# A change to a kernel

A Trainium2 kernel in raw Bass. Each change is traced through the code before it is run; then its result is given, and at the end why.

## The inputs

From the reference program:

~~~python
kernel_name = 'mk_dlrm_tower_d1_rec_r8_d8b130'
~~~

The reference program's inputs, by name, type and shape:

~~~text
dense_ctx: float32 [1024, 16]
ids: int32 [1024, 24]
tbl_0: float32 [125000, 16]
tbl_1: float32 [1250, 16]
tbl_2: float32 [1000, 16]
tbl_3: float32 [1000, 16]
tbl_4: float32 [1000, 16]
tbl_5: float32 [125000, 16]
tbl_6: float32 [12500, 16]
tbl_7: float32 [1250, 16]
tbl_8: float32 [1250, 16]
tbl_9: float32 [1000, 16]
tbl_10: float32 [125000, 16]
tbl_11: float32 [12500, 16]
tbl_12: float32 [125000, 16]
tbl_13: float32 [1000, 16]
tbl_14: float32 [12500, 16]
tbl_15: float32 [1000, 16]
tbl_16: float32 [1250, 16]
tbl_17: float32 [1000, 16]
tbl_18: float32 [125000, 16]
tbl_19: float32 [1250, 16]
tbl_20: float32 [1000, 16]
tbl_21: float32 [1000, 16]
tbl_22: float32 [1250, 16]
tbl_23: float32 [1250, 16]
W_top1: float32 [208, 512]
b_top1: float32 [512]
W_top2: float32 [512, 256]
b_top2: float32 [256]
W_top3: float32 [256, 1]
L0_rec_W0: float32 [576, 64]
L0_rec_W1: float32 [1536, 64]
L0_rec_W2: float32 [1536, 64]
~~~

## The kernel

This version passes the check below.

~~~python
from contextlib import ExitStack
import concourse.bass as bass
from concourse import mybir
F32 = mybir.dt.float32
ALU = mybir.AluOpType
ACT = mybir.ActivationFunctionType
AX = mybir.AxisListType
BATCH, F, D, H, DENSE = 1024, 24, 16, 64, 16
M1, M2 = 512, 256
TILE_ROWS = 128
TILES = BATCH // TILE_ROWS
UNITS = 2 * TILES
W = 4
GROUPS = UNITS // W
ROWS_U = TILE_ROWS // 2
COLS = ROWS_U * D
HALF = COLS // 2
RB = 8
PAUSE = 768
KB = HALF // 128
FR, HR = 8, 16
NI, NJ = F // FR, H // HR
NP2 = NI * NJ
J3 = F // 2 + 1
ROWS_Q = KB * RB
GQ = W * ROWS_Q
GROWS = 2 * GQ
QUARTERS = 4
ZR = 5
AS = 3
WARM = (40, 16, 16, 4)
BURST = 3
PER_SLOT = NI + NP2
def x1_at(u):
    return NP2 // 2 if u < 2 else 0
def made_x1(u, i):
    return i + 1 if u == 0 else NI + PER_SLOT * (u - 1) + x1_at(u - 1) + i + 1
def made_x2(u, n):
    return NI + PER_SLOT * u + (NI if u + 1 < UNITS and n >= x1_at(u) else 0) + n + 1
def made_b(u, j):
    return j + 1 if u == 0 else NJ + u
def uses(u):
    return u // 2 + 1
def cin_tower(nc, dense_t, ids, tables, w0a, w0b, w1, w2, wt1, bt1, wt2, bt2, wt3, ident, mask, pick, out):
    x0_dram = nc.dram_tensor("x0_scratch", [TILES, F, 2 * COLS], F32, kind="Internal").ap()
    ctx = ExitStack()
    with ctx:
        def sb(name, shape, dt=F32):
            return ctx.enter_context(nc.sbuf_tensor(name, shape, dt))
        def bank(name, banks=1):
            return ctx.enter_context(nc.psum_tensor(name, [128, 512 * banks], F32))
        def sem(name):
            return ctx.enter_context(nc.semaphore(name))
        ids_sb = sb("ids_sb", [128, TILES * F], mybir.dt.int32)
        id_sb = sb("id_sb", [128, 128])
        mask_sb = sb("mask_sb", [128, RB])
        pick_sb = sb("pick_sb", [128, NJ, 128])
        first_sb = sb("first_sb", [128, RB])
        pause_sb = sb("pause_sb", [128, PAUSE])
        w0_sb = sb("w0_sb", [128, NI, H])
        w0m_sb = sb("w0m_sb", [128, NI, H])
        w0s_sb = sb("w0s_sb", [128, NI, H])
        w1_sb = sb("w1_sb", [128, NI, NJ, H])
        w2_sb = sb("w2_sb", [128, F // 2, H])
        wt1a_sb = sb("wt1a_sb", [H + DENSE, M1])
        wt1b_sb = sb("wt1b_sb", [2 * H, M1])
        wt2_sb = sb("wt2_sb", [128, M1 // 128, M2])
        wt3_sb = sb("wt3_sb", [128, M2 // 128])
        bt1_sb = sb("bt1_sb", [128, M1 // 128])
        bt2_sb = sb("bt2_sb", [128, M2 // 128])
        x0_rows = [sb(f"x0_rows{p}", [128, F * D]) for p in range(2)]
        x0_quarters = [sb(f"x0_quarters{e}", [128, COLS // QUARTERS]) for e in range(2)]
        A = [[sb(f"A{a}{i}", [128, COLS]) for i in range(NI)] for a in range(AS)]
        C = [[sb(f"C{e}{i}", [128, COLS]) for i in range(NI)] for e in range(2)]
        B_sb = [sb(f"B_sb{k}", [128, COLS]) for k in range(NJ - 1)]
        Z = [sb(f"Z{r}", [128, COLS]) for r in range(ZR)]
        x1_sb = [sb(f"x1_sb{e}", [128, HALF]) for e in range(2)]
        x2_sb = sb("x2_sb", [128, HALF])
        x2_rows = sb("x2_rows", [128, KB, 128])
        x0_diag = [sb(f"x0_diag{e}", [128, 2 * KB, 2 * J3, RB]) for e in range(2)]
        G = sb("G", [128, J3, GROWS])
        z1_q = sb("z1_q", [128, BATCH // 2])
        dense_y = sb("dense_y", [2 * DENSE + 1, BATCH])
        dense_sb, y_sb = dense_y[0:DENSE, :], dense_y[2 * DENSE:2 * DENSE + 1, :]
        z1_dense = sb("z1_dense", [H + DENSE, GROWS])
        z23 = sb("z23", [128, GROWS])
        h1 = [sb(f"h1_{m}", [128, GROWS]) for m in range(M1 // 128)]
        h2 = [sb(f"h2_{m}", [128, GROWS]) for m in range(M2 // 128)]
        ps_b = [bank(f"ps_b{e}", 2) for e in range(2)]
        ps_x2, ps_x1, ps_tower = bank("ps_x2"), bank("ps_x1"), bank("ps_tower")
        ps_turn = bank("ps_turn")
        ids_in = sem("ids_in")
        gathered_part = [sem(f"gathered_part{i}") for i in range(NI)]
        gathered = [sem(f"gathered{p}") for p in range(2)]
        part_stored = [sem(f"part_stored{i}") for i in range(NI)]
        x0_stored = [sem(f"x0_stored{p}") for p in range(2)]
        ident_in, mask_in, pick_in, w0_in, w1_in, tower_in = (sem(n) for n in (
            "ident_in", "mask_in", "pick_in", "w0_in", "w1_in", "tower_in"))
        A_in = [[sem(f"A_in{a}{i}") for i in range(NI)] for a in range(AS)]
        C_in = [[sem(f"C_in{e}{i}") for i in range(NI - 1)] for e in range(2)]
        c2_in = sem("c2_in")
        b_in = [sem(f"b_in{k}") for k in range(NJ - 1)]
        quarters_in = [sem(f"quarters_in{e}") for e in range(2)]
        y_stored = sem("y_stored")
        paused = sem("paused")
        z_used, b_made, x2_turned, x0_turned, g_summed = (sem(n) for n in (
            "z_used", "b_made", "x2_turned", "x0_turned", "g_summed"))
        z3_summed, h1_summed, h2_summed, y_summed = (sem(n) for n in (
            "z3_summed", "h1_summed", "h2_summed", "y_summed"))
        c_copied, b_copied = sem("c_copied"), sem("b_copied")
        x1_copied, x2_copied, x2r_copied, diag_ready, g_copied = (sem(n) for n in (
            "x1_copied", "x2_copied", "x2r_copied", "diag_ready", "g_copied"))
        z12_ready, z3_ready, h1_ready, h2_ready, y_ready = (sem(n) for n in (
            "z12_ready", "z3_ready", "h1_ready", "h2_ready", "y_ready"))
        z_ready, z1_ready, w0_ready, diag_fixed = (sem(n) for n in ("z_ready", "z1_ready", "w0_ready", "diag_fixed"))
        PARTS = ((0, GQ - ROWS_Q), (GQ - ROWS_Q, GQ))
        def of_part(rows, part):
            a, b = PARTS[part]
            return rows.rearrange("p (q c) -> p q c", q=2)[:, :, a:b]
        def h1_bank(m):
            return ps_b[m // 2][:, 512 * (m % 2):512 * (m % 2) + GROWS]
        def h2_bank(m):
            return (ps_x2, ps_turn)[m]
        def after(engine, semaphore, count):
            if count > 0:
                engine.wait_ge(semaphore, count)
        def wait_stored(engine, t):
            if t == 0:
                for i in range(NI):
                    engine.wait_ge(part_stored[i], 16)
            else:
                engine.wait_ge(x0_stored[t % 2], 16 * ((t + 1) // 2))
        block = ctx.enter_context(nc.Block())
        @block.gpsimd
        def _(pool):
            pool.wait_ge(ids_in, 16)
            def gather(t, f, landed):
                pool.indirect_dma_start(
                    out=x0_rows[t % 2][:, f * D:(f + 1) * D], out_offset=None, in_=tables[f],
                    in_offset=bass.IndirectOffsetOnAxis(ap=ids_sb[:, t * F + f:t * F + f + 1], axis=0),
                ).then_inc(landed, 16)
            for f in range(F):
                gather(0, f, gathered_part[f // FR])
            pool.wait_ge(part_stored[NI - 1], 16)
            for t in range(1, TILES):
                if t >= 2:
                    wait_stored(pool, t - 2)
                for f in range(F):
                    if f % BURST == 0:
                        pool.memset(pause_sb[:, :], 0.0).then_inc(paused, 1)
                        pool.wait_ge(paused, (F * (t - 1) + f) // BURST + 1)
                    after(pool, z_ready, PER_SLOT * (2 * t - 5) + 2 * PER_SLOT * f // F)
                    gather(t, f, gathered[t % 2])
        @block.sync
        def _(sp):
            sp.dma_start(ids_sb[:, :], ids).then_inc(ids_in, 16)
            sp.dma_start(id_sb[:, :], ident).then_inc(ident_in, 16)
            sp.dma_start(mask_sb[:, :], mask).then_inc(mask_in, 16)
            sp.dma_start(w0_sb[:, :, :], w0a).then_inc(w0_in, 16)
            sp.dma_start(w0m_sb[:, :, :], w0b).then_inc(w0_in, 16)
            sp.dma_start(pick_sb[:, :, :], pick).then_inc(pick_in, 16)
            sp.dma_start(w1_sb[:, :, :, :], w1).then_inc(w1_in, 16)
            def store_rows(t, fs, stored):
                v = x0_dram[t:t + 1, fs, :].rearrange("t f (b d) -> (t b) f d", d=D)
                src = x0_rows[t % 2][:, D * fs.start:D * fs.stop].rearrange("p (f d) -> p f d", d=D)
                sp.dma_start(v, src).then_inc(stored, 16)
            def store_tile(t):
                sp.wait_ge(gathered[t % 2], 16 * F * ((t + 1) // 2))
                store_rows(t, slice(0, F), x0_stored[t % 2])
            def rows_of(u, at, n):
                e = u % 2
                return x0_dram[u // 2:u // 2 + 1, at:at + n, COLS * e:COLS * (e + 1)]
            def load_a(u, i):
                sp.dma_start(A[u % AS][i][:, :], rows_of(u, FR * i, FR).to_broadcast([HR, FR, COLS]))\
                    .then_inc(A_in[u % AS][i], 16)
            def load_c(u, i):
                src = rows_of(u, FR * i, HR).rearrange("t f c -> (t f) c").unsqueeze(1)
                sp.dma_start(C[u % 2][i][:, :], src.to_broadcast([HR, FR, COLS])).then_inc(C_in[u % 2][i], 16)
            def load_c2_half(i):
                half = C[0][NI - 1][64:128, :] if i == 0 else C[0][NI - 1][0:64, :]
                src = rows_of(0, FR * i, FR).rearrange("t f c -> (t f) c").unsqueeze(1)
                sp.dma_start(half, src.to_broadcast([FR, FR, COLS])).then_inc(c2_in, 16)
            def load_b(u, k):
                j = k + 1
                if k == 0:
                    sp.wait_ge(x1_copied, u + 1)
                if u > 1:
                    sp.wait_ge(b_copied, (NJ - 1) * (u - 2) + k + 1)
                for q in range(2):
                    src = x1_sb[u % 2][H * q + j:H * (q + 1):NJ, :].unsqueeze(1)
                    sp.dma_start(B_sb[k][:, HALF * q:HALF * (q + 1)], src.to_broadcast([HR, FR, HALF]))\
                        .then_inc(b_in[k], 16)
            def load_quarters(u):
                src = rows_of(u, 0, F).rearrange("t f (h c) -> (t f) h c", h=QUARTERS)
                sp.dma_start(x0_quarters[u % 2][0:QUARTERS * F, :], src).then_inc(quarters_in[u % 2], 16)
            for i in range(NI):
                sp.wait_ge(gathered_part[i], 16 * FR)
                store_rows(0, slice(FR * i, FR * (i + 1)), part_stored[i])
                sp.wait_ge(part_stored[i], 16)
                if i > 0:
                    load_c(0, i - 1)
                load_a(0, i)
                if i != 1:
                    load_c2_half(i)
            for i in range(NI):
                load_a(1, i)
            for i in range(NI - 1):
                load_c(1, i)
            load_quarters(0)
            load_quarters(1)
            for u in range(2, UNITS):
                if u == 2:
                    for k in range(NJ - 1):
                        load_b(u - 1, k)
                    store_tile(1)
                if u % 2 == 0:
                    wait_stored(sp, u // 2)
                sp.wait_ge(z_ready, made_x1(u - 2, NI - 1))
                for i in range(NI - 1):
                    load_c(u, i)
                for i in range(NI):
                    if u >= AS:
                        sp.wait_ge(z_ready, made_x2(u - AS, NP2 - NI + i))
                    load_a(u, i)
                if u > 2:
                    for k in range(NJ - 1):
                        load_b(u - 1, k)
                if u % 2 == 1 and u + 1 < UNITS:
                    store_tile((u + 1) // 2)
                sp.wait_ge(x0_turned, u - 1)
                load_quarters(u)
                if u == W - 1:
                    for dst, src in ((w2_sb[:, :, :], w2), (wt1a_sb[:, :], wt1[0]), (wt1b_sb[:, :], wt1[1]),
                                     (wt2_sb[:, :, :], wt2), (wt3_sb[:, :], wt3), (bt1_sb[:, :], bt1),
                                     (bt2_sb[:, :], bt2), (dense_sb[:, :], dense_t)):
                        sp.dma_start(dst, src).then_inc(tower_in, 16)
            for k in range(NJ - 1):
                load_b(UNITS - 1, k)
            sp.wait_ge(y_ready, GROUPS)
            sp.dma_start(out, y_sb[:, :]).then_inc(y_stored, 16)
            sp.wait_ge(y_stored, 16)
        @block.vector
        def _(dve):
            dve.wait_ge(mask_in, 16)
            for e in range(2):
                for k in range(2 * KB):
                    nc.vector.tensor_copy(x0_diag[e][:, k, F, :], mask_sb[:, :])
                last = nc.vector.memset(x0_diag[e][:, :, F + 1, :], 0.0)
                nc.vector.memset(x0_quarters[e][QUARTERS * F:128, :], 0.0)
            last.then_inc(diag_fixed, 1)
            dve.wait_ge(w0_in, 32)
            nc.vector.tensor_tensor(w0s_sb[:, :, :], w0_sb[:, :, :], w0m_sb[:, :, :], ALU.add)\
                .then_inc(w0_ready, 1)
            def cross1(u, i):
                s = made_x1(u, i) - 1
                dve.wait_ge(A_in[u % AS][i], 16 * (u // AS + 1))
                if i < NI - 1:
                    dve.wait_ge(C_in[u % 2][i], 16 * uses(u))
                elif u == 0:
                    dve.wait_ge(c2_in, 32)
                else:
                    dve.wait_ge(c_copied, 2 * u)
                after(dve, z_used, s - ZR + 1)
                nc.vector.tensor_tensor(Z[s % ZR][:, :], A[u % AS][i][:, :], C[u % 2][i][:, :], ALU.mult).then_inc(z_ready, 1)
            def cross2(u, n):
                s, j, i = made_x2(u, n) - 1, n // NI, n % NI
                if i == 0:
                    if u == 0 or j == 0:
                        dve.wait_ge(b_made, made_b(u, j))
                    else:
                        dve.wait_ge(b_copied, (NJ - 1) * (u - 1) + j)
                after(dve, z_used, s - ZR + 1)
                nc.vector.tensor_tensor(Z[s % ZR][:, :], A[u % AS][i][:, :], ps_b[j % 2][:, :], ALU.mult)\
                    .then_inc(z_ready, 1)
            def sum_x1(u):
                dve.wait_ge(x1_copied, u + 1)
                nc.vector.tensor_reduce(
                    z1_q[:, u * ROWS_Q:(u + 1) * ROWS_Q],
                    x1_sb[u % 2][:, :].rearrange("p (b d) -> p b d", d=D), AX.X, ALU.add)\
                    .then_inc(z1_ready, 1)
            for i in range(NI):
                cross1(0, i)
            sum_x1(0)
            for u in range(UNITS):
                for n in range(NP2):
                    if n == x1_at(u) and u + 1 < UNITS:
                        for i in range(NI):
                            cross1(u + 1, i)
                    cross2(u, n)
                    if n == x1_at(u) + 4 and u + 1 < UNITS:
                        sum_x1(u + 1)
        def mm(out, lhsT, rhs, start=True, stop=True):
            return nc.tensor.matmul(out, lhsT, rhs, start=start, stop=stop)
        @block.tensor
        def _(pe):
            def keep_warm(n):
                for _ in range(n):
                    nc.tensor.transpose(ps_tower[:, 0:128], id_sb[:, :], id_sb[:, :])
            def cross1(u, i):
                s = made_x1(u, i) - 1
                if i == 0:
                    after(pe, x1_copied, u)
                pe.wait_ge(z_ready, s + 1)
                for q in range(2):
                    m = mm(ps_x1[H * q:H * (q + 1), :], w0s_sb[:, i, :], Z[s % ZR][:, HALF * q:HALF * (q + 1)],
                           i == 0, i == NI - 1)
                m.then_inc(z_used, 1)
            def make_b(u, j):
                if j == 0:
                    pe.wait_ge(x1_copied, u + 1)
                if j >= 2:
                    pe.wait_ge(z_ready, made_x2(u, NI * (j - 2) + NI - 1))
                elif u > 0:
                    pe.wait_ge(z_ready, made_x2(u - 1, NI * (j + 2) + NI - 1))
                for q in range(2):
                    m = mm(ps_b[j % 2][:, HALF * q:HALF * (q + 1)], pick_sb[H * q:H * (q + 1), j, :],
                           x1_sb[u % 2][H * q:H * (q + 1), :])
                m.then_inc(b_made, 1)
            def cross2(u, n):
                s, j, i = made_x2(u, n) - 1, n // NI, n % NI
                if n == 0:
                    after(pe, x2_copied, u)
                pe.wait_ge(z_ready, s + 1)
                for q in range(2):
                    m = mm(ps_x2[H * q:H * (q + 1), :], w1_sb[:, i, j, :], Z[s % ZR][:, HALF * q:HALF * (q + 1)],
                           n == 0, n == NP2 - 1)
                m.then_inc(z_used, 1)
            def turn_x2(u):
                pe.wait_ge(x2_copied, u + 1)
                pe.wait_ge(diag_ready, u + 1)
                for k in range(KB):
                    last = nc.tensor.transpose(ps_turn[:, 128 * k:128 * (k + 1)],
                                               x2_sb[:, 128 * k:128 * (k + 1)], id_sb[:, :])
                last.then_inc(x2_turned, 1)
            def turn_x0(u):
                pe.wait_ge(quarters_in[u % 2], 16 * uses(u))
                after(pe, g_copied, 2 * u)
                for k in range(2):
                    last = nc.tensor.transpose(ps_turn[:, 128 * k:128 * (k + 1)],
                                               x0_quarters[u % 2][:, 128 * k:128 * (k + 1)], id_sb[:, :])
                last.then_inc(x0_turned, 1)
            def sum_g(u, q, bank=ps_turn):
                if q == 0:
                    pe.wait_ge(x2r_copied, u + 1)
                elif bank is ps_turn:
                    pe.wait_ge(g_copied, 2 * u + 1)
                for k in range(KB):
                    for par in range(2):
                        last = mm(bank[H * par:H * (par + 1), J3 * RB * k:J3 * RB * (k + 1)],
                                  x2_rows[:, k, H * q:H * (q + 1)],
                                  x0_diag[u % 2][:, KB * q + k, par:2 * J3:2, :])
                last.then_inc(g_summed, 1)
            def sum_z3(g, js=range(F // 2)):
                if js[0] == 0:
                    pe.wait_ge(g_copied, 2 * W * (g + 1))
                    after(pe, y_ready, g)
                for j in js:
                    for q in range(2):
                        last = mm(ps_tower[H * (1 - q):H * (2 - q), 0:GQ], w2_sb[:, j, :],
                                  G[:, j, GQ * q:GQ * (q + 1)], j == 0, j == F // 2 - 1)
                if js[-1] == F // 2 - 1:
                    last.then_inc(z3_summed, 1)
            def sum_h1(g, m, banks=(ps_tower,)):
                if m == 0:
                    pe.wait_ge(z12_ready, 4 * (g + 1))
                    pe.wait_ge(z3_ready, 2 * (g + 1))
                if m >= len(banks):
                    pe.wait_ge(h1_ready, M1 // 128 * g + m + 1 - len(banks))
                ps = banks[m % len(banks)]
                for k, (weights, rows) in enumerate(((wt1a_sb, z1_dense), (wt1b_sb, z23))):
                    for e in range(2):
                        at = 128 * m + 64 * e
                        last = mm(ps[64 * e:64 * (e + 1), 0:GROWS], weights[:, at:at + 64], rows[:, :], k == 0, k == 1)
                last.then_inc(h1_summed, 1)
            def sum_h2(g, m, banks=(ps_tower,)):
                pe.wait_ge(h1_ready, M1 // 128 * (g + 1))
                if m >= len(banks):
                    pe.wait_ge(h2_ready, M2 // 128 * g + m + 1 - len(banks))
                for k in range(M1 // 128):
                    for e in range(2):
                        at = 128 * m + 64 * e
                        last = mm(banks[m % len(banks)][64 * e:64 * (e + 1), 0:GROWS], wt2_sb[:, k, at:at + 64],
                                  h1[k][:, :], k == 0, k == M1 // 128 - 1)
                last.then_inc(h2_summed, 1)
            def sum_y(g, parts=M2 // 128):
                pe.wait_ge(h2_ready, M2 // 128 * g + parts)
                for k in range(M2 // 128):
                    last = mm(ps_tower[0:1, 0:GROWS], wt3_sb[:, k:k + 1], h2[k][:, :], k == 0, k == M2 // 128 - 1)
                last.then_inc(y_summed, 1)
            def last_z3(part, bank, js):
                g, (a, b) = GROUPS - 1, PARTS[part]
                if js[0] == 0:
                    pe.wait_ge(g_copied, 2 * (W * g + b // ROWS_Q))
                    after(pe, y_ready, g)
                for j in js:
                    for q in range(2):
                        last = mm(bank[H * (1 - q):H * (2 - q), a:b], w2_sb[:, j, :],
                                  G[:, j, GQ * q + a:GQ * q + b], j == 0, j == F // 2 - 1)
                if js[-1] == F // 2 - 1:
                    last.then_inc(z3_summed, 1)
            def last_h1(part, m, bank):
                g = GROUPS - 1
                if m == 0:
                    pe.wait_ge(z12_ready, 4 * g + 4 + part)
                    pe.wait_ge(z3_ready, 2 * (g + part + 1))
                if part == 1:
                    pe.wait_ge(h1_ready, M1 // 128 * g + m + 1)
                for k, (weights, rows) in enumerate(((wt1a_sb, z1_dense), (wt1b_sb, z23))):
                    for e in range(2):
                        at = 128 * m + 64 * e
                        last = mm(of_part(bank[64 * e:64 * (e + 1), 0:GROWS], part), weights[:, at:at + 64],
                                  of_part(rows[:, :], part), k == 0, k == 1)
                last.then_inc(h1_summed, 1)
            def last_h2(part, m, bank):
                g = GROUPS - 1
                if part == 1:
                    pe.wait_ge(h2_ready, M2 // 128 * g + m + 1)
                for k in range(M1 // 128):
                    if m == 0:
                        pe.wait_ge(h1_ready, M1 // 128 * (g + part) + k + 1)
                    for e in range(2):
                        at = 128 * m + 64 * e
                        last = mm(of_part(bank[64 * e:64 * (e + 1), 0:GROWS], part), wt2_sb[:, k, at:at + 64],
                                  of_part(h1[k][:, :], part), k == 0, k == M1 // 128 - 1)
                last.then_inc(h2_summed, 1)
            def tower(g, w, n):
                if w == 0 and n in (8, 9, 10):
                    at = 4 * (n - 8)
                    sum_z3(g, range(at, at + F // 6))
                if w == 1 and n in (1, 5, 8):
                    sum_h1(g, (1, 5, 8).index(n))
                if (w, n) == (2, 1):
                    sum_h1(g, 3)
                if (w, n) == (2, 8):
                    sum_h2(g, 0)
                if (w, n) == (3, 1):
                    sum_h2(g, 1)
                if (w, n) == (3, 8):
                    sum_y(g)
            def slot(u):
                g, w = u // W, u % W
                if u == W:
                    pe.wait_ge(tower_in, 16 * 8)
                for n in range(NP2):
                    if n == x1_at(u) and u + 1 < UNITS:
                        for i in range(NI):
                            cross1(u + 1, i)
                    if n == 0 and u > 1:
                        turn_x2(u - 1)
                    cross2(u, n)
                    if n == 0 and u == 1:
                        turn_x2(u - 1)
                    if n in (2, 5) and u == 0:
                        make_b(u, n // NI + 2)
                    if u > 0 and n in (2, 4):
                        sum_g(u - 1, n // 2 - 1)
                    if n == 7:
                        turn_x0(u)
                        if u + 1 < UNITS:
                            make_b(u + 1, 0)
                    if g > 0:
                        tower(g - 1, w, n)
            pe.wait_ge(ident_in, 16)
            pe.wait_ge(part_stored[1], 16)
            keep_warm(WARM[0])
            pe.wait_ge(w0_ready, 1)
            for i in range(NI):
                cross1(0, i)
                keep_warm(WARM[1 + i])
            pe.wait_ge(pick_in, 16)
            make_b(0, 0)
            make_b(0, 1)
            pe.wait_ge(w1_in, 16)
            pe.wait_ge(diag_fixed, 1)
            for u in range(UNITS):
                slot(u)
            last_z3(0, ps_tower, range(F // 4))
            turn_x2(UNITS - 1)
            last_z3(0, ps_tower, range(F // 4, F // 2))
            sum_g(UNITS - 1, 0)
            sum_g(UNITS - 1, 1, ps_x1)
            last_h1(0, 0, h1_bank(0))
            last_z3(1, ps_tower, range(F // 2))
            for m in range(1, M1 // 128):
                last_h1(0, m, h1_bank(m))
            for m in range(M1 // 128):
                last_h1(1, m, h1_bank(m))
            pe.wait_ge(g_copied, 2 * UNITS)
            for part in range(2):
                for m in range(M2 // 128):
                    last_h2(part, m, h2_bank(m))
            sum_y(GROUPS - 1, 2 * M2 // 128)
        @block.scalar
        def _(act):
            def copy_x1(u):
                act.wait_ge(z_used, made_x1(u, NI - 1))
                if u >= 2:
                    act.wait_ge(b_made, made_b(u - 2, NJ - 1))
                    act.wait_ge(z1_ready, u - 1)
                nc.scalar.copy(x1_sb[u % 2][:, :], ps_x1[:, :]).then_inc(x1_copied, 1)
            def copy_c(u):
                for i in range(NI - 1):
                    act.wait_ge(C_in[u % 2][i], 16 * uses(u))
                if u >= 2:
                    act.wait_ge(z_ready, made_x1(u - 2, NI - 1))
                c = C[u % 2]
                nc.scalar.copy(c[NI - 1][0:64, :], c[1][64:128, :]).then_inc(c_copied, 1)
                nc.scalar.copy(c[NI - 1][64:128, :], c[0][0:64, :]).then_inc(c_copied, 1)
            def copy_b(u, k):
                act.wait_ge(b_in[k], 32 * u)
                if k > 0:
                    act.wait_ge(z_ready, made_x2(u, NI * k - 1))
                else:
                    act.wait_ge(z_ready, made_x2(u - 1, NP2 - 1))
                nc.scalar.copy(ps_b[(k + 1) % 2][:, :], B_sb[k][:, :]).then_inc(b_copied, 1)
            def copy_x2(u):
                act.wait_ge(z_used, made_x2(u, NP2 - 1))
                after(act, x2_turned, u)
                nc.scalar.copy(x2_sb[:, :], ps_x2[:, :]).then_inc(x2_copied, 1)
            def copy_x2_rows(u):
                act.wait_ge(x2_turned, u + 1)
                after(act, g_summed, 2 * u)
                nc.scalar.copy(x2_rows[:, :, :].rearrange("p k n -> p (k n)"), ps_turn[:, :])\
                    .then_inc(x2r_copied, 1)
            def spread_x0(u):
                act.wait_ge(x0_turned, u + 1)
                after(act, g_summed, 2 * (u - 1))
                for b in range(RB):
                    last = nc.scalar.activation(
                        x0_diag[u % 2][:, :, 0:F, b].rearrange("p (h k) f -> p k h f", k=2),
                        ps_turn[:, 0:256].rearrange("p (k f h) -> p k h f", k=2, h=QUARTERS)[:, :, :, 0:F],
                        ACT.Copy, scale=mask_sb[:, b:b + 1])
                last.then_inc(diag_ready, 1)
            def copy_g(u, q, bank=ps_turn):
                g, w = u // W, u % W
                act.wait_ge(g_summed, 2 * u + q + 1)
                if w == 0 and q == 0:
                    after(act, z3_summed, g)
                    after(act, z12_ready, 4 * g)
                at = GQ * q + ROWS_Q * w
                nc.scalar.copy(
                    G[:, :, at:at + ROWS_Q].rearrange("p j (k b) -> p k j b", b=RB),
                    bank[:, 0:KB * J3 * RB].rearrange("p (k j b) -> p k j b", k=KB, j=J3))\
                    .then_inc(g_copied, 1)
            def copy_z12(g):
                act.wait_ge(z1_ready, W * (g + 1))
                act.wait_ge(g_copied, 2 * W * (g + 1))
                after(act, h1_summed, M1 // 128 * g)
                for q in range(2):
                    nc.scalar.copy(z1_dense[0:H, GQ * q:GQ * (q + 1)],
                                   z1_q[H * q:H * (q + 1), GQ * g:GQ * (g + 1)]).then_inc(z12_ready, 1)
                nc.scalar.copy(z1_dense[H:H + DENSE, :], dense_sb[:, GROWS * g:GROWS * (g + 1)])\
                    .then_inc(z12_ready, 1)
                nc.scalar.copy(z23[0:H, :], G[0:H, J3 - 1, :]).then_inc(z12_ready, 1)
            def copy_z3(g):
                act.wait_ge(z3_summed, g + 1)
                for q in range(2):
                    nc.scalar.copy(z23[H:2 * H, GQ * q:GQ * (q + 1)], ps_tower[H * (1 - q):H * (2 - q), 0:GQ])\
                        .then_inc(z3_ready, 1)
            def relu_h1(g, m, banks=(ps_tower,)):
                act.wait_ge(h1_summed, M1 // 128 * g + m + 1)
                if m == 0:
                    after(act, h2_summed, M2 // 128 * g)
                nc.scalar.activation(h1[m][:, :], banks[m % len(banks)][:, 0:GROWS], ACT.Relu, bias=bt1_sb[:, m:m + 1])\
                    .then_inc(h1_ready, 1)
            def relu_h2(g, m, banks=(ps_tower,)):
                act.wait_ge(h2_summed, M2 // 128 * g + m + 1)
                if m == 0:
                    after(act, y_summed, g)
                nc.scalar.activation(h2[m][:, :], banks[m % len(banks)][:, 0:GROWS], ACT.Relu, bias=bt2_sb[:, m:m + 1])\
                    .then_inc(h2_ready, 1)
            def last_z1():
                g = GROUPS - 1
                act.wait_ge(z1_ready, UNITS)
                act.wait_ge(h1_summed, M1 // 128 * g)
                for q in range(2):
                    nc.scalar.copy(z1_dense[0:H, GQ * q:GQ * (q + 1)],
                                   z1_q[H * q:H * (q + 1), GQ * g:GQ * (g + 1)]).then_inc(z12_ready, 1)
                nc.scalar.copy(z1_dense[H:H + DENSE, :], dense_sb[:, GROWS * g:GROWS * (g + 1)])\
                    .then_inc(z12_ready, 1)
            def last_z2(part):
                act.wait_ge(g_copied, 2 * (UNITS - 1 + part))
                nc.scalar.copy(of_part(z23[0:H, :], part), of_part(G[0:H, J3 - 1, :], part)).then_inc(z12_ready, 1)
            def last_copy_z3(part, bank):
                a, b = PARTS[part]
                act.wait_ge(z3_summed, GROUPS + part)
                for q in range(2):
                    nc.scalar.copy(z23[H:2 * H, GQ * q + a:GQ * q + b], bank[H * (1 - q):H * (2 - q), a:b])\
                        .then_inc(z3_ready, 1)
            def last_relu_h1(part, m):
                g = GROUPS - 1
                act.wait_ge(h1_summed, M1 // 128 * (g + part) + m + 1)
                if part == 0 and m == 0:
                    act.wait_ge(h2_summed, M2 // 128 * g)
                nc.scalar.activation(of_part(h1[m][:, :], part), of_part(h1_bank(m), part), ACT.Relu,
                                     bias=bt1_sb[:, m:m + 1]).then_inc(h1_ready, 1)
            def last_relu_h2(part, m):
                g = GROUPS - 1
                act.wait_ge(h2_summed, M2 // 128 * (g + part) + m + 1)
                if part == 0 and m == 0:
                    act.wait_ge(y_summed, g)
                nc.scalar.activation(of_part(h2[m][:, :], part), of_part(h2_bank(m)[:, 0:GROWS], part), ACT.Relu,
                                     bias=bt2_sb[:, m:m + 1]).then_inc(h2_ready, 1)
            def copy_y(g):
                act.wait_ge(y_summed, g + 1)
                nc.scalar.copy(y_sb[:, GROWS * g:GROWS * (g + 1)], ps_tower[0:1, 0:GROWS]).then_inc(y_ready, 1)
            def slot(u):
                g, w = u // W, u % W
                if u == W:
                    act.wait_ge(tower_in, 16 * 8)
                towers = g > 0
                if u > 0:
                    copy_x2(u - 1)
                if 2 <= u < UNITS - 1:
                    copy_x1(u + 1)
                if u > 0:
                    copy_x2_rows(u - 1)
                    copy_b(u, 1)
                if towers and w == 1:
                    relu_h1(g - 1, 0)
                if towers and w == 2:
                    relu_h1(g - 1, 3)
                if towers and w == 3:
                    relu_h2(g - 1, 1)
                if u > 0:
                    copy_g(u - 1, 0)
                    copy_b(u, 2)
                    copy_g(u - 1, 1)
                if u == 1:
                    copy_c(2)
                if u < 2:
                    copy_x1(u + 1)
                elif u + 2 < UNITS:
                    copy_c(u + 2)
                if towers and w == 0:
                    copy_z12(g - 1)
                if towers and w == 1:
                    relu_h1(g - 1, 1)
                spread_x0(u)
                if towers and w == 0:
                    copy_z3(g - 1)
                if towers and w == 1:
                    relu_h1(g - 1, 2)
                if towers and w == 2:
                    relu_h2(g - 1, 0)
                if towers and w == 3:
                    copy_y(g - 1)
                if u + 1 < UNITS:
                    copy_b(u + 1, 0)
                if u == 1:
                    copy_c(3)
            act.wait_ge(mask_in, 16)
            nc.scalar.copy(first_sb[:, :], mask_sb[:, :])
            copy_x1(0)
            copy_c(1)
            for u in range(UNITS):
                slot(u)
            last_z1()
            last_z2(0)
            copy_x2(UNITS - 1)
            copy_x2_rows(UNITS - 1)
            last_copy_z3(0, ps_tower)
            copy_g(UNITS - 1, 0)
            copy_g(UNITS - 1, 1, ps_x1)
            last_z2(1)
            last_relu_h1(0, 0)
            last_copy_z3(1, ps_tower)
            for m in range(1, M1 // 128):
                last_relu_h1(0, m)
            for m in range(M1 // 128):
                last_relu_h1(1, m)
            for part in range(2):
                for m in range(M2 // 128):
                    last_relu_h2(part, m)
            copy_y(GROUPS - 1)
def kernel(**inputs):
    import numpy as np
    import concourse.bacc as bacc
    from concourse import mybir as mb
    from concourse.bass_utils import run_bass_kernel_spmd
    a = {k: np.asarray(v) for k, v in inputs.items()}
    w0 = a["L0_rec_W0"].reshape(F, F, H)
    w0a = np.zeros((HR, FR, NI, H), w0.dtype)
    w0b = np.zeros((HR, FR, NI, H), w0.dtype)
    for i in range(NI):
        for g in range(HR):
            w0a[g, :, i] = w0[FR * i:FR * (i + 1), (FR * i + g) % F]
            if g >= FR:
                w0b[g, :, i] = w0[(FR * i + g) % F, FR * i:FR * (i + 1)]
    w1 = a["L0_rec_W1"].reshape(NI, FR, HR, NJ, H).transpose(2, 1, 0, 3, 4)
    w2 = a["L0_rec_W2"].reshape(F // 2, 128, H).transpose(1, 0, 2)
    wt1 = a["W_top1"]
    pick = np.tile(np.repeat(np.eye(H, dtype=np.float32).reshape(H, HR, NJ).transpose(0, 2, 1), FR, axis=2), (2, 1, 1))
    arrays = {
        "dense_t": a["dense_ctx"].reshape(GROUPS, W, 2, ROWS_Q, DENSE).transpose(4, 0, 2, 1, 3).reshape(DENSE, BATCH),
        "ids": a["ids"].reshape(TILES, 128, F).transpose(1, 0, 2).reshape(128, TILES * F),
        "w0a": w0a.reshape(128, NI, H),
        "w0b": w0b.reshape(128, NI, H),
        "w1": w1.reshape(128, NI, NJ, H),
        "w2": w2,
        "wt1_z1_dense": np.concatenate([wt1[0:H], wt1[3 * H:]], axis=0),
        "wt1_z2_z3": wt1[H:3 * H],
        "bt1": a["b_top1"].reshape(M1 // 128, 128).transpose(1, 0),
        "wt2": a["W_top2"].reshape(M1 // 128, 128, M2).transpose(1, 0, 2),
        "bt2": a["b_top2"].reshape(M2 // 128, 128).transpose(1, 0),
        "wt3": a["W_top3"].reshape(M2 // 128, 128).transpose(1, 0),
        "ident": np.eye(128, dtype=np.float32),
        "mask": np.repeat(np.eye(RB, dtype=np.float32), 128 // RB, axis=0),
        "pick": pick,
    }
    for f in range(F):
        arrays[f"tbl_{f}"] = a[f"tbl_{f}"]
    nc = bacc.Bacc("TRN2", target_bir_lowering=False, num_devices=1)
    arrays = {k: np.ascontiguousarray(v) for k, v in arrays.items()}
    ap = {k: nc.dram_tensor(k, v.shape, mb.dt.from_np(v.dtype), kind="ExternalInput").ap()
          for k, v in arrays.items()}
    out = nc.dram_tensor("y", (1, BATCH), F32, kind="ExternalOutput").ap()
    cin_tower(nc, ap["dense_t"], ap["ids"], [ap[f"tbl_{f}"] for f in range(F)], ap["w0a"], ap["w0b"],
              ap["w1"], ap["w2"], (ap["wt1_z1_dense"], ap["wt1_z2_z3"]), ap["bt1"], ap["wt2"], ap["bt2"],
              ap["wt3"], ap["ident"], ap["mask"], ap["pick"], out)
    y = run_bass_kernel_spmd(nc, [arrays], core_ids=[0]).results[0]["y"]
    return y.reshape(GROUPS, 2, W, ROWS_Q).transpose(0, 2, 1, 3).reshape(BATCH, 1)
~~~

## The check

Each version is built for the chip and then run in the instruction-level simulator with its race detector on. The run must end, and the outputs must be finite and agree with the reference within bounds. A version can fail by a data race, a semaphore race, a deadlock, NaN or inf, wrong values, a read of memory that it has not written, or a refusal by the build. The simulator fills memory that was never written with NaN and refuses most reads of bytes that still belong to an earlier tile.

## Change 1, to the kernel above

~~~diff
--- before.py
+++ after.py
@@ -107,7 +107,8 @@
             "z_used", "b_made", "x2_turned", "x0_turned", "g_summed"))
         z3_summed, h1_summed, h2_summed, y_summed = (sem(n) for n in (
             "z3_summed", "h1_summed", "h2_summed", "y_summed"))
-        c_copied, b_copied = sem("c_copied"), sem("b_copied")
+        c_copied = sem("c_copied")
+        b_copied = sem("b_copied")
         x1_copied, x2_copied, x2r_copied, diag_ready, g_copied = (sem(n) for n in (
             "x1_copied", "x2_copied", "x2r_copied", "diag_ready", "g_copied"))
         z12_ready, z3_ready, h1_ready, h2_ready, y_ready = (sem(n) for n in (
@@ -142,15 +143,34 @@
             for f in range(F):
                 gather(0, f, gathered_part[f // FR])
             pool.wait_ge(part_stored[NI - 1], 16)
+            def copy_c(u, half):
+                c = C[u % 2]
+                if half == 0:
+                    for i in range(NI - 1):
+                        pool.wait_ge(C_in[u % 2][i], 16 * uses(u))
+                    if u >= 2:
+                        pool.wait_ge(z_ready, made_x1(u - 2, NI - 1))
+                    pool.tensor_copy(c[NI - 1][0:64, :], c[1][64:128, :]).then_inc(c_copied, 1)
+                else:
+                    pool.tensor_copy(c[NI - 1][64:128, :], c[0][0:64, :]).then_inc(c_copied, 1)
+            pauses = 0
             for t in range(1, TILES):
                 if t >= 2:
                     wait_stored(pool, t - 2)
+                copies = {6: (1, 0), 9: (1, 1)} if t == 1 else {18: (2, 0), 21: (2, 1)} if t == 2 else {
+                    6: (2 * t - 3, 0), 9: (2 * t - 3, 1), 18: (2 * t - 2, 0), 21: (2 * t - 2, 1)}
                 for f in range(F):
-                    if f % BURST == 0:
+                    if f in copies:
+                        copy_c(*copies[f])
+                    elif f % BURST == 0:
+                        pauses += 1
                         pool.memset(pause_sb[:, :], 0.0).then_inc(paused, 1)
-                        pool.wait_ge(paused, (F * (t - 1) + f) // BURST + 1)
+                        pool.wait_ge(paused, pauses)
                     after(pool, z_ready, PER_SLOT * (2 * t - 5) + 2 * PER_SLOT * f // F)
                     gather(t, f, gathered[t % 2])
+            for u in range(2 * TILES - 3, UNITS):
+                for half in range(2):
+                    copy_c(u, half)
         @block.sync
         def _(sp):
             sp.dma_start(ids_sb[:, :], ids).then_inc(ids_in, 16)
@@ -498,14 +518,6 @@
                     act.wait_ge(b_made, made_b(u - 2, NJ - 1))
                     act.wait_ge(z1_ready, u - 1)
                 nc.scalar.copy(x1_sb[u % 2][:, :], ps_x1[:, :]).then_inc(x1_copied, 1)
-            def copy_c(u):
-                for i in range(NI - 1):
-                    act.wait_ge(C_in[u % 2][i], 16 * uses(u))
-                if u >= 2:
-                    act.wait_ge(z_ready, made_x1(u - 2, NI - 1))
-                c = C[u % 2]
-                nc.scalar.copy(c[NI - 1][0:64, :], c[1][64:128, :]).then_inc(c_copied, 1)
-                nc.scalar.copy(c[NI - 1][64:128, :], c[0][0:64, :]).then_inc(c_copied, 1)
             def copy_b(u, k):
                 act.wait_ge(b_in[k], 32 * u)
                 if k > 0:
@@ -626,12 +638,8 @@
                     copy_g(u - 1, 0)
                     copy_b(u, 2)
                     copy_g(u - 1, 1)
-                if u == 1:
-                    copy_c(2)
                 if u < 2:
                     copy_x1(u + 1)
-                elif u + 2 < UNITS:
-                    copy_c(u + 2)
                 if towers and w == 0:
                     copy_z12(g - 1)
                 if towers and w == 1:
@@ -647,12 +655,9 @@
                     copy_y(g - 1)
                 if u + 1 < UNITS:
                     copy_b(u + 1, 0)
-                if u == 1:
-                    copy_c(3)
             act.wait_ge(mask_in, 16)
             nc.scalar.copy(first_sb[:, :], mask_sb[:, :])
             copy_x1(0)
-            copy_c(1)
             for u in range(UNITS):
                 slot(u)
             last_z1()
~~~

### Trace

1. Hunks in order.
 - `c_copied` and `b_copied` are now declared on two lines. The names and the count are unchanged.
 - Pool gains `copy_c(u, half)`. It reads C[u%2][1][64:128] or C[u%2][0][0:64] and writes C[u%2][2], and it touches C_in, z_ready and c_copied. A `copies` table is added, a `pauses` counter replaces the old formula, and a tail loop is added.
 - ACT loses the definition of `copy_c`.
 - ACT loses three call sites: `copy_c(2)` and `copy_c(u + 2)` before or after copy_x1, and `copy_c(3)` and `copy_c(1)`.

2. Constants: NI=3, NJ=4, NP2=12, PER_SLOT=15, UNITS=16, TILES=8. made_x1(u,2) is 3 for u=0. For u=1 it is 3+0+6+3=12, and for u>=2 it is 3+15(u-1)+0+3 when u-1>=2. For u=2, x1_at(1)=6, which gives 3+15+6+3=27. So for unit 1 the cross1 of the next unit also starts at n=6, because x1_at(u) is NP2//2 for u<2.

3. Is every unit copied once, and in order? t=1 gives unit 1, and t=2 gives unit 2. t=3 gives 3 and 4, t=4 gives 5 and 6, and t=7 gives 11 and 12. The tail `range(2 * TILES - 3, UNITS)` is 13, 14, 15. Each has half 0 and then half 1, so c_copied reaches 2u exactly after unit u. That matches `dve.wait_ge(c_copied, 2 * u)`. Unit 0 still uses c2_in. The coverage is complete.

4. Does the pause counting stay exact? The keys 6, 9, 18, 21 are multiples of BURST=3, so each copy replaces one pause. t=1 has 8 burst points less 2, which leaves 6 pauses. t=2 reaches 12. t=3 has 4 pauses and reaches 16. Each memset increments by 1 and the wait is for `pauses`, so the wait equals the number issued. No value is unreachable, and each memset of pause_sb is waited on before the next.

5. Are the bytes read by the copy ready? Half 0 waits `C_in[u % 2][i]` for i=0,1 at 16*uses(u). Unit 1 waits for 16, unit 2 for 32 (load_c(0,·) and load_c(2,·)), and unit 15 for 128. Each DMA adds 16, so the full counts are required. Half 1 has no wait of its own, but it follows in the Pool stream after half 0's waits, and those covered C_in[0] too. Could the source be reloaded before half 1 finishes? `load_c(u+2)` waits z_ready made_x1(u, 2). That increment follows DVE's wait for c_copied 2u, which needs both halves complete. No reload can overtake the read, and no later C_in increment can satisfy the earlier wait.

6. Is the destination free? C[u%2][2] was last read by cross1(u-2,2), and the copy waits `made_x1(u - 2, NI - 1)`. For u=2 that is z_ready 3, and cross1(0,2) itself waited c2_in 32, so the earlier DMA writes are ordered too. For u=1 the buffer C[1][2] is fresh. Half 1 comes after the same wait.

7. The Trainium skill's GPSIMD Engine Reference warns that a Pool instruction may start while other cores still write the previous one's output. Does one half read the other's output? Half 0 reads C[..][1] and writes C[..][2][0:64]. Half 1 reads C[..][0] and writes C[..][2][64:128]. The regions are disjoint and no copied bytes are read on Pool. Copies two units apart into one buffer are separated by z_ready, behind c_copied. The dependence does not exist.

8. Is the operand legal? It is an fp32 SBUF to SBUF tensor_copy of 64 partitions, starting at 64 and 0 or the reverse, with 1024 elements. No PSUM is touched. The same shift ran on ACT. The Trainium skill does not state a ban on differing start partitions for Pool. Sharing ports with DVE costs time only. Some risk remains here.

9. Deadlock, first trips. In t=1 the gather thresholds are 15·(-3)+30f//24, which is negative. copy_c(1) at f=6 needs load_c(1,·), and sp issues those with nothing pending beyond part_stored, which Pool has already fed. The remaining gathers then follow. DVE gets c_copied 2 and cross1(1,2) proceeds. In t=2, f=18, copy_c(2) needs sp's u=2. That is load_b(1,0), which waits x1_copied 2 (from cross1(1), now free). store_tile(1) waits gathered[1] 384, finished in t=1, and then z_ready is 3. Between the halves, f=20 waits z_ready -15+25=10. DVE blocks on cross1(2,2) only after reaching 26. The wait is met.

10. Middle trip, t=5: copies are units 7 and 8. copy_c(7) needs sp u=7. Before it, u=6 does load_c(6) (tile 3), load_a(6) with z_ready made_x2(3,·), load_b(5) with x1_copied 6, and x0_turned 5. All come from slots 3 and 4, where DVE needs only c_copied 12, and copy_c(6) ran in t=4. Gathers before f=9 wait at most 75+10=85. DVE is held at cross1(7,2) only after 3+90+2=95. copy_c(8) needs load_c(8) and so tile 4 stored. Its gathers ended in t=4, and store_tile(4) is at sp u=7, after load_b(6), which needs x1_copied 7 from slot 5. The z_ready wait at f=20 is 75+25=100. DVE is held for unit 8 at 110. No cycle closes, since tile 5's gathers are first wanted by sp at u=9.

11. Last trip, t=7: units 11 and 12. Gathers at f=22,23 wait at most 135+28=163. DVE is held at cross1(13,2) after 3+180+2=185. So the gathers finish before copy_c(13) is needed. The tail then waits for load_c(13), (14) and (15). Unit 14 needs tile 7, stored at sp u=13 from gathers already issued. Everything drains.

12. What did ACT lose? The waits on C_in and z_ready made_x1(u-2,2). Did another ACT write lean on them? copy_x1(u+1) overwrites x1 of u-1. Its readers are PE (`b_made`), DVE (`z1_ready`) and the load_b(u-1) DMAs, covered by `act.wait_ge(b_in[k], 32 * u)` for k=0..2 in slot u-1. copy_b waits made_x2 itself. spread_x0 waits x0_turned and g_summed, copy_g waits g_summed and z3_summed, and copy_x2 waits z_used and x2_turned. None needs C_in. Only DVE waits on c_copied, so moving its producer leaves a single incrementing engine, whose queue the Trainium skill calls strict FIFO.

13. Weighing: counts, buffer reuse and slot order all close. The riskiest new access is half 1's unguarded read of C[u%2][0] and write of C[u%2][2], separated from half 0 by gathers. It is closed by half 0's waits in the same stream and by `dve.wait_ge(c_copied, 2 * u)`. The forecast is a pass, with a little doubt left for Pool's partition-shifted copy.

Verdict before the run: it passes the check (chance of passing: 88 in 100).

### Result

The version failed with a data race.

~~~text
RaceCondition: Serialization hazard (Pool instruction with Q7 core 4 reading SBUF partitions 64-79 then Pool instruction with Q7 core 0 reading SBUF partitions 64-79): the earlier instruction completes at semaphore $105 >= 96 and engine Pool has only waited for $105 >= 0 when the current instruction issues; two Q7 cores both reading, or both writing, the same 16 SBUF partitions at the same time can corrupt data and hang the Pool engine (seen on trn2 hardware). Make the Pool engine wait for the earlier instruction's completion before it issues the current one.
Earlier instruction:
I-147 :  PL DMACopy out=[dt.float32@x0_rows1_set+80:[[384, 128], [1, 16]]] in=[dt.float32@tbl_5_set:[[16, 125000], [1, 16]], dt.int32@ids_sb_set+29:[[192, 128], [1, 1]], R[Pool_last_index_145]] queue=qPoolDynamic mode=Copy oob_is_err=True cce_op=AluOpType.bypass single_packet=False ant_dge_precooked=False  update:S[gathered1]+=16
Current instruction:
I-150 :  PL TensorCopy wait:S[C_in11]>=16 out=[dt.float32@C12_set:[[1024, 64], [1, 1024]]] in=[dt.float32@C11_set+65536:[[1024, 64], [1, 1024]]]  update:S[c_copied]++1
~~~

## Trying a fix

The message pairs gather f=5 of tile 1 (I-147, whose sixth increment makes `gathered1` 96) with half 0 of unit 1 (I-150). The gather reads `ids_sb` from partition 0, so Q7 core 4 serves partitions 64-79. The copy reads `c[1][64:128, :]`, and cores are counted from 64, so core 0 serves them. Before the copy, Pool waits on `C_in`, never on `gathered`; the replaced memset started at 0. Step 7 compared bytes only. The slip also runs forwards: half 0 can meet the next gather, and half 1 writes 64-127 through cores 0-3 before a full memset. A repair must order all issued gathers before each copy, both parities, and each copy before later Pool work. The half-swap needs the shifted operands, so waits in `copy_c` are the place.

~~~diff
--- before.py
+++ after.py
@@ -144,5 +144,7 @@
                 gather(0, f, gathered_part[f // FR])
             pool.wait_ge(part_stored[NI - 1], 16)
-            def copy_c(u, half):
+            def copy_c(u, half, t, f):
+                pool.wait_ge(gathered[t % 2], 16 * (F * ((t - 1) // 2) + f))
+                after(pool, gathered[(t - 1) % 2], 16 * F * (t // 2))
                 c = C[u % 2]
                 if half == 0:
@@ -154,4 +156,5 @@
                 else:
                     pool.tensor_copy(c[NI - 1][64:128, :], c[0][0:64, :]).then_inc(c_copied, 1)
+                pool.wait_ge(c_copied, 2 * (u - 1) + half + 1)
             pauses = 0
             for t in range(1, TILES):
@@ -162,5 +165,5 @@
                 for f in range(F):
                     if f in copies:
-                        copy_c(*copies[f])
+                        copy_c(*copies[f], t, f)
                     elif f % BURST == 0:
                         pauses += 1
@@ -171,5 +174,5 @@
             for u in range(2 * TILES - 3, UNITS):
                 for half in range(2):
-                    copy_c(u, half)
+                    copy_c(u, half, TILES - 1, F)
         @block.sync
         def _(sp):
~~~

At the first copy the new wait is `gathered[1]` at 96, exactly the six gathers issued. In the tail the counts are 1536 and 1152, for four odd and three even tiles. Tile 0 is ordered through `part_stored`. Every count covers only DMAs already issued, so no new cycle arises, and `c_copied` is raised in order by Pool alone. The remaining doubt is a hazard in the moved copies that the first stop hid. Chance of passing: 86 in 100.

The patched version passed the check.

The run confirms that the added waits clear the report, but it tests no hunk alone, and the patched version was not run on a chip. The copies stay on Pool. The patch cures the fault with more order than needed. "must order all issued gathers before each copy" is too strong: half 1 reads `c[0][0:64, :]`, so cores 0-3 serve 0-63, as in a gather. "each copy before later Pool work" is too strong as well: half 1 has to finish before the next memset, but with a gather after it no two different cores both read, or both write, the same partitions. Overlap of gathers and copies is given up.

## Why change 1 failed

The deciding rule comes from the message: two Q7 cores must not both read, or both write, the same 16 SBUF partitions at once. The hazard is over cores and partitions, even where no bytes are shared. Before the change ACT made these copies, and Pool's only compute instruction was an unshifted memset. A chip can be harmed too: the message reports corrupted data and a hung Pool engine, seen on trn2 hardware.

The trace in hindsight. Step 8 took the start partition as a question of legality. It leaned on "The same shift ran on ACT", which has no Q7 cores, and left only an unnamed risk. Which core serves partition 64 when the operand starts there was never asked.

Step 7 quoted the warning about unsynchronised cores, but tested only copies against copies and only for copied bytes. The gathers that step 13 places between the halves were never paired with the copies. Step 13 ranked half 1 as the riskiest new access and called it closed, but the reported instruction is half 0, and the waits it cites order bytes, not Q7 cores.

The strict FIFO of step 12 holds within each Q7 core and orders nothing between cores.

Steps 3 and 4 hold: the coverage of units and the recounted pauses are right. Three slips decide nothing. Step 1 lists four removed call sites, not three. In step 10, slots 3 and 4 need `c_copied` 10, not 12. In step 12, the wait for k=0 stands in slot u-2, not u-1.

To carry over. When compute work is given to Pool and an operand starts above partition 0, map its Q7 cores from that start and compare them with every Pool instruction still in flight, gathers included. Where two different cores both read, or both write, the same 16 partitions, look for a Pool wait on the earlier completion, even if no bytes are shared.
